# A change to a kernel

A Trainium2 kernel in Tile. Each change is traced through the code before it is run; then its result is given, and at the end why.

## The inputs

From the reference program:

~~~python
kernel_name = 'mk_seq_preln_d1_jaxref_r4_56402a'
_drawn_inputs = setup_inputs
def setup_inputs(seed: int=0):
    np.random.seed(seed)
    _w = jnp.asarray
    def _L0_attn_setup():
        import jax, jax.numpy as jnp
        import numpy as np
        EMBED_DIM = 512
        NUM_HEADS = 32
        HEAD_DIM = EMBED_DIM // NUM_HEADS
        BATCH = 2
        SEQ_LEN = 512
        key = jax.random.key(seed)
        ks = jax.random.split(key, 5)
        scale = 1.0 / np.sqrt(EMBED_DIM)
        x = jax.random.normal(ks[0], (BATCH, SEQ_LEN, EMBED_DIM), dtype=jnp.float32)
        Wq = jax.random.normal(ks[1], (EMBED_DIM, EMBED_DIM), dtype=jnp.float32) * scale
        Wk = jax.random.normal(ks[2], (EMBED_DIM, EMBED_DIM), dtype=jnp.float32) * scale
        Wv = jax.random.normal(ks[3], (EMBED_DIM, EMBED_DIM), dtype=jnp.float32) * scale
        Wo = jax.random.normal(ks[4], (EMBED_DIM, EMBED_DIM), dtype=jnp.float32) * scale
        return {'x': x, 'Wq': Wq, 'Wk': Wk, 'Wv': Wv, 'Wo': Wo}
    _L0_attn_in = _L0_attn_setup()
    def _L0_ffn_setup():
        import jax, jax.numpy as jnp
        import numpy as np
        HIDDEN = 512
        INTER = 1376
        LUT_SIZE = 16
        def _ghost_linear(x, idx, lut):
            w = lut[idx]
            return jnp.einsum('bsh,oh->bso', x, w)
        key = jax.random.key(seed)
        k_x, k_lut, k_g, k_u, k_d = jax.random.split(key, 5)
        x = jax.random.normal(k_x, (2, 1024, HIDDEN), dtype=jnp.float32)
        lut = jax.random.normal(k_lut, (LUT_SIZE,), dtype=jnp.float32) * 0.02
        gate_idx = jax.random.randint(k_g, (INTER, HIDDEN), 0, LUT_SIZE, dtype=jnp.int32)
        up_idx = jax.random.randint(k_u, (INTER, HIDDEN), 0, LUT_SIZE, dtype=jnp.int32)
        down_idx = jax.random.randint(k_d, (HIDDEN, INTER), 0, LUT_SIZE, dtype=jnp.int32)
        return {'x': x, 'lut': lut, 'gate_idx': gate_idx, 'up_idx': up_idx, 'down_idx': down_idx}
    _L0_ffn_in = _L0_ffn_setup()
    _d = {'L0_attn_x': _L0_attn_in['x'], 'L0_attn_Wq': _L0_attn_in['Wq'], 'L0_attn_Wk': _L0_attn_in['Wk'], 'L0_attn_Wv': _L0_attn_in['Wv'], 'L0_attn_Wo': _L0_attn_in['Wo'], 'L0_ffn_lut': _L0_ffn_in['lut'], 'L0_ffn_gate_idx': _L0_ffn_in['gate_idx'], 'L0_ffn_up_idx': _L0_ffn_in['up_idx'], 'L0_ffn_down_idx': _L0_ffn_in['down_idx']}
    _x0 = _d['L0_attn_x']
    _d['L0_attn_x'] = jax.random.normal(jax.random.fold_in(jax.random.key(seed), 1), (2, 2048, 512), dtype=_x0.dtype)
    del _x0
    return _d
def setup_inputs(seed=0):
    import zlib
    import numpy as np
    out = dict(_drawn_inputs(seed))
    spreads = {}
    factors = {}
    for name, (base, spread) in spreads.items():
        noise = np.random.default_rng([zlib.crc32(name.encode()), seed]).standard_normal(out[name].shape)
        drawn = base * np.exp(spread * noise) if base else spread * noise
        out[name] = jnp.asarray(drawn.astype(out[name].dtype))
    for name, factor in factors.items():
        out[name] = (out[name] * factor).astype(out[name].dtype)
    return out
~~~

## The kernel

This version passes the check below. Parts that the changes do not touch are left out, as marked.

~~~python
from contextlib import ExitStack
import concourse.bass as bass
import concourse.tile as tile
from concourse import mybir
from concourse._compat import with_exitstack
from concourse.masks import make_identity
F32 = mybir.dt.float32
BF16 = mybir.dt.bfloat16
I32 = mybir.dt.int32
I16 = mybir.dt.int16
AF = mybir.ActivationFunctionType
ALU = mybir.AluOpType
AX = mybir.AxisListType
ENG = mybir.EngineType
PSUM = bass.MemoryType.PSUM
DRAM = bass.MemoryType.DRAM
P = 128
H = 256
EPS = 1e-5
QK_SCALE = 0.25
@with_exitstack
def tile_attn_ffn(
# ... lines 23 to 34 left out
):
    nc = tc.nc
    B, S, E = x.shape
    KB = E // P
    NLUT = lut.shape[1]
    INTER = down_idx.shape[0]
    J = 4
    CH = J * P
    NCH = B * S // CH
    CPB = S // CH
    NBLK = NCH * J
    NPR = NCH // 2
    FT = [(f, min(P, INTER - f)) for f in range(0, INTER, P)]
    NFT = len(FT)
    NPAIR = NFT // 2
    assert E == 512 and NLUT == 16 and S % CH == 0 and NFT == 2 * NPAIR + 1
    assert B == 2 and NCH == 8
    Q = 32
    xr = x.rearrange("b s e -> (b s) e").rearrange("(c p j) e -> c p j e", p=P, j=J)
# ... lines 54 to 57 left out
    const = ctx.enter_context(tc.tile_pool(name="const", bufs=1))
    small = ctx.enter_context(tc.tile_pool(name="small", bufs=3))
    wdp = ctx.enter_context(tc.tile_pool(name="wdp", bufs=1))
    dram = ctx.enter_context(tc.tile_pool(name="dram", bufs=1, space=DRAM))
    ident = const.tile([P, P], F32, tag="ident", name="ident")
    lut_sb = const.tile([P, NLUT], F32, tag="lut", name="lut_sb")
    lut_x = const.tile([P, NLUT // 2], I32, tag="lutx", name="lut_x")
    eps_sb = const.tile([P, 1], F32, tag="eps", name="eps_sb")
    lut_i = lut_sb.bitcast(I32)
    wd = wdp.tile([P, NFT, E], F32, tag="wd", name="wd")
    nd = dram.tile([NCH, P, KB, J, P], F32, tag="nd", name="nd")
    xnd = dram.tile([NCH, P, KB, J, P], F32, tag="xnd", name="xnd")
    hd = dram.tile([NCH, NFT, P, CH], F32, tag="hd", name="hd")
    keep = tc.alloc_tile_pool(name="keep", bufs=1)
    def room(tag, name):
        return keep.tile([P, J, E], F32, tag=tag, name=name)
    wgu = tc.alloc_tile_pool(name="wgu", bufs=2)
    sums = tc.alloc_tile_pool(name="sums", bufs=10)
    gub = tc.alloc_tile_pool(name="gub", bufs=1, side="right")
    xnp = tc.alloc_tile_pool(name="xnp", bufs=1, side="right")
    def sub(dest, a, b):
        nc.vector.tensor_tensor(dest, a, b, ALU.subtract)
    def add(dest, a, b):
        nc.vector.tensor_tensor(dest, a, b, ALU.add)
    class Norm:
        def __init__(self, c, name, back=None):
            self.name, self.back = f"{name}{c}", back
            if back:
                self.std, self.mean = back.rstd, back.nmr
            self.rstd = const.tile([P, J], F32, tag=f"rstd_{self.name}", name=f"rstd_{self.name}")
            self.nmr = const.tile([P, J], F32, tag=f"nmr_{self.name}", name=f"nmr_{self.name}")
            self.minus, self.scale = -1.0, 1.0
        def stats(self, j, block):
            if j == 0:
                self.mv = small.tile([P, J, 2], F32, tag="mv", name=f"mv_{self.name}")
                self.r0 = small.tile([P, J], F32, tag="r0", name=f"r0_{self.name}")
                self.q = small.tile([P, J], F32, tag="q", name=f"q_{self.name}")
            st = small.tile([P, 6], F32, tag="st", name=f"st_{self.name}_{j}")
            nc.vector.bn_stats(st, block)
            nc.vector.bn_aggr(self.mv[:, j, :], st)
        def sums(self, j, total, block):
            if j == 0:
                self.mv = small.tile([P, J, 2], F32, tag="mv", name=f"mv_{self.name}")
                self.r0 = small.tile([P, J], F32, tag="r0", name=f"r0_{self.name}")
                self.q = small.tile([P, J], F32, tag="q", name=f"q_{self.name}")
            mean, var = self.mv[:, j, 0:1], self.mv[:, j, 1:2]
            junk = xnp.tile([P, E], BF16, tag="junk", name=f"junk_{self.name}_{j}", bufs=1)
            nc.scalar.mul(mean, total, -1.0 / E)
            nc.scalar.activation(junk, block, AF.Square, bias=mean, accum_out=var)
            self.minus, self.scale = 1.0, 1.0 / E
        def sqrt(self, a, b):
            nc.scalar.activation(self.r0[:, a:b], self.mv[:, a:b, 1], AF.Sqrt, bias=eps_sb, scale=self.scale)
        def first(self, block):
            self.xn = xnp.tile([P, KB, 2, P], F32, tag="xn", name=f"xn_{self.name}_0", bufs=2)
            x = block.rearrange("p (i e) -> p i e", i=KB)
            half = KB // 2
            self.rest(0, 1, lambda: nc.vector.tensor_scalar(
                self.xn[:, half:, 0, :], x[:, half:, :], self.mv[:, 0, 0:1], self.rstd[:, 0:1],
                ALU.subtract, ALU.mult,
            ))
            nc.scalar.activation(
                self.xn[:, :half, 0, :], x[:, :half, :], AF.Identity,
                bias=self.nmr[:, 0:1], scale=self.rstd[:, 0:1],
            )
        def rest(self, a, b, between=lambda: None):
            r0, q = self.r0[:, a:b], self.q[:, a:b]
            mean, var = self.mv[:, a:b, 0], self.mv[:, a:b, 1]
# ... lines 125 to 127 left out
            if self.scale != 1.0:
                nc.vector.tensor_scalar_mul(var, var, self.scale)
            stt(q, var, EPS, r0, ALU.add, ALU.mult)
            stt(q, q, -0.5, r0, ALU.mult, ALU.mult)
            stt(rstd, q, 1.5, r0, ALU.add, ALU.mult)
            between()
            stt(nmr, mean, self.minus, rstd, ALU.mult, ALU.mult)
            if self.back:
                nc.vector.reciprocal(self.std[:, a:b], rstd)
                nc.vector.tensor_scalar_mul(self.mean[:, a:b], mean, -self.minus)
        def pair(self, j, block, quarters=False):
            if j % 2 == 0:
                self.xn = xnp.tile([P, KB, 2, P], F32, tag="xn", name=f"xn_{self.name}_{j}", bufs=2)
            to = self.xn[:, :, j % 2, :]
            if quarters:
                to = to.rearrange("p i (m a) -> p m i a", a=Q)
                block = block.rearrange("p (m i a) -> p m i a", i=KB, a=Q)
            else:
                block = block.rearrange("p (i e) -> p i e", i=KB)
            self.normed(j, block, to)
            return self.xn
        def store(self, j, dest):
            if j % 2:
                nc.scalar.dma_start(dest[:, :, j - 1 : j + 1, :], self.xn)
        def undone(self, j, xn, to):
            nc.scalar.activation(
                to.rearrange("p (m i a) -> p i m a", i=KB, a=Q),
                xn.rearrange("p i (m a) -> p i m a", a=Q), AF.Identity,
                bias=self.mean[:, j : j + 1], scale=self.std[:, j : j + 1],
            )
        def normed(self, j, block, to):
            nc.scalar.activation(
                to, block, AF.Identity, bias=self.nmr[:, j : j + 1],
                scale=self.rstd[:, j : j + 1],
            )
    class Job:
        def __init__(self, name, rows, cols, load, dest, after, gate):
            self.name, self.rows, self.cols = name, rows, cols
            self.load, self.dest, self.after, self.gate = load, dest, after, gate
        def fetch(self, queue=nc.gpsimd):
            self.idx = gub.tile([P, 1024], I32, tag="idx", name=f"idx_{self.name}", bufs=2)[
                : self.rows, : self.cols
            ]
            self.load(queue, self.idx)
        def cast(self):
            self.b3 = self.bits("b3", 2)
            nc.scalar.copy(self.b3, self.idx)
        def bits(self, tag, bufs):
            t = gub.tile([P, 1024], I16, tag=tag, name=f"{tag}_{self.name}", bufs=bufs)
            return t[: self.rows, : self.cols]
        def ops(self):
            rows, f, idx, b3 = self.rows, self.cols / 1024, self.idx, self.b3
            vec = nc.vector
            w = self.dest()
            b1, b2 = self.bits("b1", 1), self.bits("b2", 1)
            vec.tensor_scalar(b1, b3, 2, None, ALU.bitwise_and)
            vec.tensor_scalar(b2, b3, 4, None, ALU.bitwise_and)
            yield 0.2 + 0.54 * f
            vec.tensor_scalar(idx, idx, 31, 31, ALU.logical_shift_left, ALU.arith_shift_right)
            yield 0.1 + 0.55 * f
            vec.tensor_scalar(b3, b3, 8, None, ALU.bitwise_and)
            yield 0.1 + 0.27 * f
            masks = [None, b1, b2, b3]
            def pick(level, at, dest):
                if level == 1:
                    k = at // 2
                    vec.tensor_scalar(
                        dest.bitcast(I32), idx, lut_x[:rows, k : k + 1],
                        lut_i[:rows, at : at + 1], ALU.bitwise_and, ALU.bitwise_xor,
                    )
                    yield 0.2 + 0.55 * f
                    return
                yield from pick(level - 1, at, dest)
                half = 1 << (level - 1)
                t = gub.tile(
                    [P, 1024], F32, tag="pick", name=f"{self.name}_{level}_{at}", bufs=3
                )[:rows, : self.cols]
                yield from pick(level - 1, at + half, t)
                vec.copy_predicated(dest, masks[level - 1], t)
                yield 0.1 + 1.17 * f
            yield from pick(4, 0, w)
            yield from self.after()
    gu = {}
    passed = [0]
    def gu_job(f):
        f0, rows = FT[f]
        n = KB * rows
        def load(queue, idx):
            queue.dma_start(idx[:, :n], gate_idx[:, KB * f0 : KB * f0 + n])
            queue.dma_start(idx[:, n:], up_idx[:, KB * f0 : KB * f0 + n])
        def dest():
            gu[f] = {
                "w": wgu.tile([P, 2, KB, P], F32, tag="w", name=f"w_{f}"),
                "s": wgu.tile([P, 3, 2, P], F32, tag="s", name=f"s_{f}"),
            }
            flat = gu[f]["w"].rearrange("p g k r -> p (g k r)")[:, : 2 * n]
            gu[f]["flat"] = flat
            return flat
        def after():
            flat = gu[f]["flat"].rearrange("p (g k r) -> p g k r", g=2, k=KB)
            a11, a12 = flat[:, 0, 0:2, :], flat[:, 0, 2:4, :]
            a21, a22 = flat[:, 1, 0:2, :], flat[:, 1, 2:4, :]
            s1, s2, s4 = (gu[f]["s"][:, q, :, :rows] for q in range(3))
            for op, d, u, v in (
                (add, s1, a21, a22), (sub, s2, s1, a11), (sub, a21, a11, a21), (sub, s4, a12, s2)
            ):
                op(d, u, v)
                yield 0.42
            gu[f].update(
                {"11": a11, "12": a12, "S3": a21, "22": a22, "S1": s1, "S2": s2, "S4": s4}
            )
        return Job(f"gu{f}", P, 2 * n, load, dest, after, lambda: f < 2 + passed[0])
    def down_job(i, n=1):
        f0, rows = FT[i]
        def load(queue, idx):
            queue.dma_start(
                idx.rearrange("p (o e) -> p o e", o=n),
                down_idx[f0 : f0 + n * rows, :].rearrange("(o p) e -> p o e", o=n),
            )
        def dest():
            return wd[:rows, i : i + n, :].rearrange("p o e -> p (o e)")
        return Job(f"wd{i}", rows, n * E, load, dest, lambda: iter(()), lambda: True)
    jobs = [gu_job(0), gu_job(1), down_job(0, 2), down_job(2, 2), down_job(4), gu_job(2)]
    for i in range(5, NFT):
        jobs += [gu_job(i - 2), down_job(i)]
    jobs += [gu_job(f) for f in range(NFT - 2, NFT)]
    def looked_up():
        for i, job in enumerate(jobs):
            while not job.gate():
                yield None
            if i == 0:
                job.cast()
            for k, cost in enumerate(job.ops()):
                yield cost
                if k == 9 and i + 1 < len(jobs):
                    jobs[i + 1].cast()
            if i + 2 < len(jobs):
                jobs[i + 2].fetch()
    lookup = looked_up()
    owed = [0.0]
    def pump(us):
        owed[0] = min(owed[0] + us, 2 * us + 1.0)
        while owed[0] > 0:
            cost = next(lookup, None)
            if cost is None:
                return
            owed[0] -= cost
# ... lines 275 to 279 left out
    for c in range(2, 4):
        nc.sync.dma_start(xc[c], xr[c])
    jobs[0].fetch(nc.sync)
    for c in range(4, NCH):
        nc.sync.dma_start(xc[c], xr[c])
    jobs[1].fetch(nc.sync)
    def load_weight(src, tag, name):
        t = room(tag, name)
        nc.sync.dma_start(t, src.rearrange("(k p) f -> p k f", p=P))
        return t
    nc.gpsimd.memset(eps_sb, EPS)
    make_identity(nc, ident)
    nc.scalar.activation(small.tile([P, 1], F32, tag="warm", name="warm"), eps_sb, AF.Sqrt)
    pps = tc.alloc_tile_pool(name="pps", bufs=1, space=PSUM)
    def bank(name):
        return pps.tile([P, E], F32, tag="ps", name=name, bufs=8)
# ... lines 296 to 304 left out
    STORED = 3
# ... lines 306 to 318 left out
    class Operand(dict):
        def __init__(self, name, todo):
            self.name, self.todo = name, [lambda op=op: op() for op in todo]
        def new(self, tag):
            self[tag] = sums.tile([P, 2, H], F32, tag="e", name=f"{tag}_{self.name}")
            return self[tag]
    def left(t, name, order=("S2", "S4", "S1")):
        a11, a21 = t[:, 0:2, :H], t[:, 0:2, H:]
        a12, a22 = t[:, 2:4, :H], t[:, 2:4, H:]
        def s3():
            for tag in order:
                o.new(tag)
            sub(a21, a11, a21)
            o.update({"11": a11, "12": a12, "22": a22, "S3": a21})
# ... lines 333 to 336 left out
        return o
    def right(t, name, order=("T2", "T4", "T1")):
        b11, b12 = t[:, 0:2, :H], t[:, 0:2, H:]
        b21, b22 = t[:, 2:4, :H], t[:, 2:4, H:]
        def t3():
            for tag in order:
                o.new(tag)
            sub(b12, b22, b12)
            o.update({"11": b11, "21": b21, "22": b22, "T3": b12})
# ... lines 346 to 351 left out
    def gram_out(b):
        gs[b] = room(f"sq{b}", f"g_{b}")
        for i in range(KB):
            nc.scalar.copy(gs[b][:, i, i * P :], gp[b][i][:, i * P :])
    def gram_mirror(b):
        g, copies = gs[b], []
        for m in range(1, KB):
            ps = bank(f"gt_{b}_{m}")
            for i in range(m):
                nc.tensor.transpose(
                    ps[:, i * P : (i + 1) * P], g[:, i, m * P : (m + 1) * P], ident
                )
            copies.append(lambda d=g[:, m, : m * P], u=ps[:, : m * P]: nc.scalar.copy(d, u))
        return copies
    def stats1(c, *js):
        for j in js:
            ln1[c].stats(j, xc[c][:, j, :])
# ... lines 369 to 382 left out
    def second(a):
        stats1(1, a, a + 1)
        ln1[1].sqrt(a, a + 2)
        ln1[1].rest(a, a + 2)
    second(0)
    lut_pairs = lut_i.rearrange("p (k two) -> p k two", two=2)
    ahead = []
    to_store = [divmod(k, J) for k in range(STORED * J)]
    def n_stored():
        c, j = to_store.pop(0)
        t = sums.tile([P, E], F32, tag="e", name=f"n_{c}_{j}")
        ln1[c].normed(j, xc[c][:, j, :], t)
        nc.scalar.dma_start(nd[c][:, :, j, :], t.rearrange("p (i e) -> p i e", i=KB))
    for c in range(1, NCH):
        for j in range(J):
            gram(c, j)
            if c in (CPB - 1, CPB + 1, CPB + 2):
                n_stored()
            if c == 1 and j == 0:
                second(2)
            if c + 1 < NCH and j < 2:
                for i in (2 * j, 2 * j + 1):
                    ln1[c + 1].stats(i, xc[c + 1][:, i, :])
            elif c + 1 < NCH and j == 2:
                ln1[c + 1].sqrt(0, J)
                pump(0.6)
                ln1[c + 1].rest(0, J)
                pump(0.6)
            elif ahead and c > STORED + 2:
                for op in ahead[:4]:
                    op()
                del ahead[:4]
            else:
                pump(1.9)
            if c == 1 and j == 2:
                nc.vector.tensor_tensor(
                    lut_x, lut_pairs[:, :, 0], lut_pairs[:, :, 1], ALU.bitwise_xor
                )
            if c == CPB and j == 1:
                gram_out(0)
            if c == CPB + 1 and j == 3:
                wk_sb = load_weight(wk, "a0", "wk_sb")
                wq_sb = load_weight(wq, "a1", "wq_sb")
                wk_ops = right(wk_sb, "wk")
                ahead += wk_ops.todo
            if c == CPB and j == 3:
                copies = gram_mirror(0)
            if c == CPB + 1 and j == 1:
                for copy in copies:
                    copy()
                g_ops = [left(gs[0], "g_0")]
                ahead += g_ops[0].todo
    class Square:
        def __init__(self, a, b, dest, name):
            self.a, self.b, self.name = a, b, name
            self.c11, self.c12 = dest[:, 0:2, :H], dest[:, 0:2, H:]
            self.c21, self.c22 = dest[:, 2:4, :H], dest[:, 2:4, H:]
        def mm(self, ps, a, b, first):
            for m in range(2):
                for k in range(2):
                    nc.tensor.matmul(
                        ps[:, m, :], self.a[a][:, k, m * P : (m + 1) * P], self.b[b][:, k, :],
                        start=first and m == k == 0, stop=k == 1,
                        skip_group_check=not (first and m == 0),
                    )
        def view(self, tag):
            return bank(f"{tag}_{self.name}").rearrange("p (m h) -> p m h", m=2)
        def a1(self):
            self.u = self.view("ea")
            self.mm(self.u, "11", "11", True)
            nc.scalar.copy(self.c11, self.u)
        def c1(self):
            self.v = self.view("ec")
            self.mm(self.v, "S3", "T3", True)
            nc.scalar.copy(self.c22, self.v)
        def a2(self):
            self.mm(self.u, "S2", "T2", False)
            nc.scalar.copy(self.c21, self.u)
        def b1(self):
            w = self.view("eb")
            self.mm(w, "12", "21", True)
            add(self.c11, w, self.c11)
        def c2(self):
            self.mm(self.v, "22", "T4", False)
            add(self.c21, self.v, self.c21)
        def a3(self):
            self.mm(self.u, "S1", "T1", False)
            add(self.c22, self.u, self.c22)
        def a4(self):
            self.mm(self.u, "S4", "22", False)
            nc.scalar.copy(self.c12, self.u)
    before = [None]
    def square(a, b, dest, name, beside, rate=(0.7,) * 7):
        u = Square(a, b, dest, name)
        last, before[0] = before[0], u
        stages = [u.a1, u.c1, last.a4 if last else lambda: None, u.a2, u.b1, u.c2, u.a3]
        for i, stage in enumerate(stages):
            stage()
            for op in beside.get(i, ()):
                op()
            pump(rate[i])
    class Softmax:
        def __init__(self, a, name):
            self.a, self.name = a, name
            def cols(tag):
                return small.tile([P, KB], F32, tag=tag, name=f"{tag}_{name}")
            self.mx, self.nb, self.sum, self.inv = (cols(t) for t in ("mx", "nb", "sum", "inv"))
        def exp(self, h):
            r = slice(2 * h, 2 * h + 2)
            nc.vector.reduce_max(self.mx[:, r], self.a[:, r, :], axis=AX.X)
            nc.vector.tensor_scalar_mul(self.nb[:, r], self.mx[:, r], -QK_SCALE)
            for m in range(2 * h, 2 * h + 2):
                nc.scalar.activation(
                    self.a[:, m, :], self.a[:, m, :], AF.Exp, bias=self.nb[:, m : m + 1],
                    scale=QK_SCALE, accum_out=self.sum[:, m : m + 1],
                )
        def end(self, h):
            r = slice(2 * h, 2 * h + 2)
            nc.vector.reciprocal(self.inv[:, r], self.sum[:, r])
            for m in range(2 * h, 2 * h + 2):
                nc.scalar.activation(
                    self.a[:, m, :], self.a[:, m, :], AF.Copy, scale=self.inv[:, m : m + 1]
                )
# ... lines 506 to 509 left out
    p1 = [room(f"a{2 + b}", f"p1_{b}") for b in range(B)]
# ... lines 511 to 539 left out
    t1 = [room(f"a{2 + b}", f"t1_{b}") for b in range(B)]
# ... lines 541 to 550 left out
    xb, xs = {}, {}
    def block(k):
        return xc[k // J][:, k % J, :]
    def reload(t, rows, queue):
        rows = rows.rearrange("(t b) i j e -> i b t (j e)", b=Q)
        t = t.rearrange("p t (j e) -> p t (j e)", e=P)
        for i in range(KB):
            queue.dma_start(t[i * Q : (i + 1) * Q], rows[i])
        return t.rearrange("p t (j m a) -> p j m t a", j=J, a=Q)
    def turn(to, t):
        nc.vector.transpose(to.rearrange("p m (t b) -> p m t b", b=Q), t)
    N_AT = ("a0", "a1", "a0", "a1", "a2", "a3", "a1", "a3")
    def n_load(c):
        nls[c] = reload(room(N_AT[c], f"nl_{c}"), nd[c], nc.sync)
    def n_turned(k):
        if k < NBLK:
            nTs[k] = sums.tile([P, KB, P], F32, tag="e", name=f"nT_{k}")
            turn(nTs[k], nls[k // J][:, k % J])
    def y_product(k):
        ys[k] = bank(f"y_{k}")
        m = m_sb[k // (J * CPB)]
        for i in range(KB):
            nc.tensor.matmul(
                ys[k], nTs[k][:, i, :], m[:, i, :], start=(i == 0), stop=(i == KB - 1)
            )
    def added(k):
        c, j = divmod(k, J)
        total = small.tile([P, 1], F32, tag="total", name=f"total_{k}")
        nc.vector.scalar_tensor_tensor(
            block(k), ys[k], 1.0, block(k), ALU.mult, ALU.add, accum_out=total
        )
        ln2[c].sums(j, total, block(k))
        if j == J - 1:
            ln2[c].sqrt(0, J)
    def f_normed(k):
        c, j = divmod(k, J)
        ln2[c].pair(j, block(k), quarters=True)
        ln2[c].store(j, xnd[c])
    def f_place(k):
        c, j = divmod(k, J)
        if j == 0:
            xb[c] = room(f"x{c - 1}" if c else "a0", f"xb_{c}")
        return xb[c][:, :, j * P : (j + 1) * P]
    def f_load(c):
        fls[c] = reload(room(f"x{c}", f"fl_{c}"), xnd[c], nc.gpsimd)
    def f_turned(k):
        turn(f_place(k), fls[k // J][:, k % J])
    def f_sums(p):
        r = {}
        def half(tag, h):
            if tag not in r:
                r[tag] = halves.get(tag)
                if r[tag] is None:
                    r[tag] = halves[tag] = room(tag, f"xT_{tag}")
            return r[tag][:, 2 * h : 2 * h + 2, :]
        t1, t2, t4 = (half(*at) for at in SUMS_AT[p])
# ... lines 607 to 618 left out
    SUMS_AT = [
# ... lines 620 to 624 left out
    LAG = 16
    def side(k):
        if k - 1 < NBLK:
            added(k - 1)
        if 0 <= k - LAG and k < NBLK:
            f_turned(k - LAG)
        if k % J == 1 and 0 <= (k - 5) // J < NCH:
            ln2[(k - 5) // J].rest(0, J)
        if 0 <= k - 6 < NBLK:
            f_normed(k - 6)
        if k % J == 3 and 0 <= (k - 11) // J < NCH:
            f_load((k - 11) // J)
        if 0 <= k - LAG - 2 * J < 4:
            next(f_pairs[0])
    f_pairs = {p: f_sums(p) for p in range(NPR)}
    m_sb = [room(f"sq{b}", f"m_{b}") for b in range(B)]
    square(wv_ops, t1_ops[0], m_sb[0], "m_0", {4: t1_ops[1].todo[:2], 5: t1_ops[1].todo[2:]})
    square(wv_ops, t1_ops[1], m_sb[1], "m_1", {
        0: [lambda: n_load(0)], 4: [lambda: n_turned(0)],
    })
    for k in range(NBLK):
# ... lines 646 to 648 left out
        if k == 0:
            before[0].a4()
            n_turned(1)
            n_load(1)
        else:
            if k % J == 3 and k // J + 2 < NCH:
                n_load(k // J + 2)
            side(k)
        pump(1.4 if k < LAG else 0.7)
    pps.release()
    sums.release()
    ffn = tc.alloc_tile_pool(name="ffn", bufs=1, reuse_waits="tile")
    fps = tc.alloc_tile_pool(name="fps", bufs=1, space=PSUM, reuse_waits="tile")
    def psum(tag, name):
        return fps.tile([P, E], F32, tag=tag, name=name, bufs=2)
    def mm(ps, pairs, first):
        for i, (lhsT, rhs) in enumerate(pairs):
            nc.tensor.matmul(
                ps, lhsT, rhs, start=first and i == 0, stop=i == len(pairs) - 1,
                skip_group_check=not first,
            )
    class GateUp:
        def __init__(self, f, p):
            self.f, self.p, self.rows = f, p, FT[f][1]
            self.name = f"{f}_{p}"
        def pairs(self, a, b):
            return [(gu[self.f][a][:, kk, :], xs[self.p][b][:, kk, :]) for kk in range(2)]
        def view(self, tag):
            return psum(tag, f"{tag}_g_{self.name}")[: self.rows, :]
        def temp(self, tag, bufs=1):
            t = ffn.tile([P, CH], F32, tag=tag, name=f"{tag}_{self.name}", bufs=bufs)
            return t[: self.rows, :]
        def store(self, h, c):
            nc.sync.dma_start(hd[c, self.f, : self.rows, :], h)
        def a1(self):
            self.a = self.view("a")
            mm(self.a, self.pairs("11", "11"), True)
            self.p1 = self.temp("p1")
            nc.scalar.copy(self.p1, self.a)
        def c1(self):
            self.c = self.view("c")
            mm(self.c, self.pairs("S3", "T3"), True)
            self.p7 = self.temp("p7")
            nc.scalar.copy(self.p7, self.c)
        def a2(self):
            mm(self.a, self.pairs("S2", "T2"), False)
            self.u2 = self.temp("u2")
            nc.scalar.copy(self.u2, self.a)
        def c2(self):
            mm(self.c, self.pairs("22", "T4"), False)
            self.c21 = self.temp("c21")
            add(self.c21, self.c, self.u2)
        def b(self):
            b = self.view("b")
            mm(b, self.pairs("12", "21"), True)
            self.h0 = self.temp("h0", 2)
            add(self.h0, b, self.p1)
            nc.scalar.activation(self.h0, self.h0, AF.Silu)
        def a3(self):
            mm(self.a, self.pairs("S1", "T1"), False)
            self.c22 = self.temp("c22")
            add(self.c22, self.a, self.p7)
        def first(self):
            nc.vector.tensor_tensor(self.h0, self.h0, self.c21, ALU.mult)
            self.store(self.h0, 2 * self.p)
        def a4(self):
            mm(self.a, self.pairs("S4", "22"), False)
            self.h1 = self.temp("h1", 2)
            nc.scalar.activation(self.h1, self.a, AF.Silu)
        def end(self):
            nc.vector.tensor_tensor(self.h1, self.h1, self.c22, ALU.mult)
            self.store(self.h1, 2 * self.p + 1)
    class Line:
        def __init__(self, between):
            self.last, self.between = None, between
        def run(self, u, final=False):
            u.a1()
            self.between()
            u.c1()
            self.between()
            last, self.last = self.last, u
            if last is not None:
                last.a4()
                self.between()
            u.a2()
            self.between()
            u.c2()
            if last is not None:
                last.end()
            self.between()
            one, two = (u.a3, u.b) if final else (u.b, u.a3)
            one()
            self.between()
            two()
            u.first()
            self.between()
        def flush(self):
            self.last.a4()
            self.last.end()
            self.last = None
    todo = []
    def between():
        if todo:
            todo.pop(0)()
        else:
            pump(1.0)
    def late(i, turned=(), pair=None):
        def ops():
            if i < 8:
                side(NBLK + i)
            for k in turned:
                f_turned(k)
            if pair is not None:
                next(f_pairs[pair])
        todo.append(ops)
    what = [dict(turned=[k]) for k in range(NBLK - LAG, 5 * J)] + [dict(pair=1)] * 4
    what += [dict(turned=[k]) for k in range(5 * J, 6 * J)] + [dict(pair=2)] * 4
    what += [dict(turned=[k]) for k in range(6 * J, NBLK - 2)]
    what += [dict(turned=[NBLK - 2, NBLK - 1])] + [dict(pair=3)] * 4
    for i, w in enumerate(what):
        late(i, **w)
    wd_ops = []
    hps = {}
    def down_sums(pool):
        ops = []
        for i in range(NPAIR):
            t = pool.tile([P, 3, H], F32, tag=f"t{i}", name=f"dT_{i}")
# ... lines 776 to 786 left out
    class Hidden:
        ROOMS = [("a0", "x0", "a1"), ("a2", "a3", "x3")]
        def __init__(self, c):
            self.c = c
            self.tiles = []
            for i in range(NPAIR):
                h = hps[c % 2].tile([P, 2, CH], F32, tag=f"h{i}", name=f"h_{c}_{i}")
                nc.sync.dma_start(h, hd[c, 2 * i : 2 * i + 2].rearrange("o p t -> p o t"))
                self.tiles.append(h)
        def rest_of(self):
            c, rows = self.c, FT[NFT - 1][1]
            self.hr = hps[c % 2].tile([P, CH], F32, tag="hr", name=f"hr_{c}")[:rows]
            nc.sync.dma_start(self.hr, hd[c, NFT - 1, :rows, :])
# ... lines 800 to 821 left out
    class Down:
        def __init__(self, h, jj):
            self.h, self.c, self.jj, self.name = h, h.c, jj, f"{h.c}_{jj}"
            self.r = []
            if h.c % 2 == 0 and jj == 0:
                for q in range(2):
                    rows_in[q] = room(f"x{1 + q}", f"r_{h.c}_{q}")
            if not normed_in:
                normed_in.append(room("sq0", "xn_back"))
            self.n = [normed_in[0][:, 2 * jj + i, :] for i in range(2)]
            self.n = [t.rearrange("p (i e) -> p i e", i=KB) for t in self.n]
            for i, j in enumerate((jj, 2 + jj)):
                nc.sync.dma_start(self.n[i], xnd[h.c][:, :, j, :])
                self.r.append(rows_in[h.c % 2][:, 2 * jj + i, :])
        def rows(self):
            for i, j in enumerate((self.jj, 2 + self.jj)):
                ln2[self.c].undone(j, self.n[i], self.r[i])
        def at(self, a):
            return a[:, self.jj * P : (self.jj + 1) * P]
        def pairs(self, a, b):
            return [(self.at(self.h.pairs[i][a]), wd_ops[i][b]) for i in range(NPAIR)]
        def rest(self, a, b):
            rows = FT[NFT - 1][1]
            w = wd[:rows, NFT - 1, :]
            return [(self.at(self.h.rest[a]), w[:, :H] if b == "1" else w[:, H:])]
        def view(self, tag):
            return psum(tag, f"{tag}_d_{self.name}")[:, :H]
        def temp(self, tag):
            return dtp.tile([P, H], F32, tag="dt", name=f"{tag}_d_{self.name}")
        def onto(self, r, e, v):
            q = self.r[r][:, e * H : (e + 1) * H]
            add(q, q, v)
        def store_half(self, e):
            o, r = outr[self.c][:, self.jj, :], self.r[0]
            if self.c < NCH - 1 or self.jj == 0:
                if e:
                    nc.sync.dma_start(o, r)
            else:
                nc.sync.dma_start(o[:, e * H : (e + 1) * H], r[:, e * H : (e + 1) * H])
        def a1(self):
            self.a = self.view("a")
            mm(self.a, self.pairs("11", "11"), True)
            p1 = self.temp("p1")
            nc.scalar.copy(p1, self.a)
            self.onto(0, 0, p1)
        def c1(self):
            self.cc = self.view("c")
            mm(self.cc, self.pairs("S3", "T3"), True)
            p7 = self.temp("p7")
            nc.scalar.copy(p7, self.cc)
            self.onto(1, 1, p7)
        def a2(self):
            mm(self.a, self.pairs("S2", "T2"), False)
            u2 = self.temp("u2")
            nc.scalar.copy(u2, self.a)
            self.onto(1, 0, u2)
        def c2(self):
            mm(self.cc, self.pairs("22", "T4") + self.rest("2", "1"), False)
            self.onto(1, 0, self.cc)
        def b(self):
            b = self.view("b")
            mm(b, self.pairs("12", "21") + self.rest("1", "1"), True)
            self.onto(0, 0, b)
            self.store_half(0)
        def a3(self):
            mm(self.a, self.pairs("S1", "T1") + self.rest("2", "2"), False)
            self.onto(1, 1, self.a)
            nc.sync.dma_start(outr[self.c][:, 2 + self.jj, :], self.r[1])
        def a4(self):
            mm(self.a, self.pairs("S4", "22") + self.rest("12", "2"), False)
            self.onto(0, 1, self.a)
            self.store_half(1)
        def first(self):
            pass
        def end(self):
            pass
    rows_in, normed_in = {}, []
    def by_two(ops):
        return [
            lambda v=ops[i : i + 2]: [op() for op in v] for i in range(0, len(ops), 2)
        ]
    units = [(0, 0), (1, 0), (0, 1), (0, 2), (0, 3), (1, 1), (1, 2), (1, 3)]
    units += [(f, p) for f in range(2, NFT) for p in range(NPR)]
    line = Line(between)
    for f, p in units:
        while "S4" not in gu[f]:
            next(lookup)
        assert p in xs
        if f == NFT - 1 and p == 0:
            assert not todo and next(lookup, None) is None
            xnp.release()
            gub.release()
            for name in ("hp0", "dT"):
                hps[name] = tc.alloc_tile_pool(
                    name=name, bufs=1, side="right", reuse_waits="tile"
                )
            hps[0] = hps["hp0"]
            h = Hidden(0)
            todo += by_two(down_sums(hps["dT"]))
        if f == NFT - 1 and p == 1:
            h.rest_of()
            todo += by_two(h.sums())
        if f == NFT - 1 and p == 3:
            units = [Down(h, 0)]
        line.run(GateUp(f, p), final=(f, p) == (NFT - 1, NPR - 1))
        if p == NPR - 1:
            passed[0] = f + 1
    for op in todo:
        op()
    todo.clear()
    dtp = hps["dt"] = None
    for c in range(NCH):
        nxt = None
        for jj in range(2):
            if c == 0 and jj == 0:
                units[0].rows()
                line.flush()
                ffn.release()
                wgu.release()
                hps[1] = tc.alloc_tile_pool(name="hp1", bufs=1, reuse_waits="tile")
                dtp = tc.alloc_tile_pool(name="dt", bufs=6, reuse_waits="tile")
            if jj == 0 and c + 1 < NCH:
                nxt = Hidden(c + 1)
                nxt.rest_of()
            u = units.pop(0)
            if jj == 0:
                units.append(Down(h, 1))
            elif nxt is not None:
                units.append(Down(nxt, 0))
                todo += by_two(nxt.sums())
            line.run(u, final=nxt is None and jj == 1)
            if units:
                units[0].rows()
        for op in todo:
            op()
        todo.clear()
        h = nxt
    line.flush()
    for pool in (dtp, hps[1], keep, hps["dT"], hps["hp0"]):
        pool.release()
    fps.release()
_ORDER = ["x", "wq", "wk", "wvT", "wo", "lut", "gate_idx", "up_idx", "down_idx"]
def _by_blocks(idx):
    import numpy as np
    blocks = []
    for f in range(0, idx.shape[0], P):
        b = idx[f : f + P]
        blocks.append(b.reshape(b.shape[0], -1, P).transpose(2, 1, 0).reshape(P, -1))
    return np.ascontiguousarray(np.concatenate(blocks, axis=1))
def kernel(**inputs):
# ... lines 972 to 988 left out
    for name in _ORDER:
        v = np.ascontiguousarray(given[name])
        arrays[f"in_{name}_dram"] = v
        args.append(
            nc.dram_tensor(
# ... lines 994 to 996 left out
    out = nc.dram_tensor("out_0_dram", a["L0_attn_x"].shape, F32, kind="ExternalOutput").ap()
# ... lines 998 to 1002 left out
~~~

## The check

Each version is built for the chip and then run in the instruction-level simulator with its race detector on. The run must end, and the outputs must be finite and agree with the reference within bounds. A version can fail by a data race, a semaphore race, a deadlock, NaN or inf, wrong values, a read of memory that it has not written, or a refusal by the build. The simulator fills memory that was never written with NaN and refuses most reads of bytes that still belong to an earlier tile. Tile gives a tile its slot at its first write; tiles of one tag take their slots in the order in which the code first writes them, while other ready work may be reordered; a deadlock over slots is found when the kernel is built. The race detector takes semaphore waits and drains, with what follows from them, as order. Queue order serves between TensorE's matmuls and transposes, except in the row-tile case below; on another engine it does not order a compute instruction's write after an earlier compute instruction's read, whatever the distance. It also counts as data races, when nothing orders them, two engines on one PSUM bank and 32-partition quadrant, reads included; two matmuls from different row tiles of one tiling mode into one bank and quadrant; and two Pool instructions in which different Q7 cores both read or both write the same 16 partitions, the cores being counted from each operand's start partition. A wait on an engine's compute instruction covers its earlier compute instructions. Most reads of SBUF or PSUM bytes last written under another tensor's name are refused, padding included.

## Change 1, to the kernel above

~~~diff
--- before.py
+++ after.py
@@ -71,7 +71,7 @@
     keep = tc.alloc_tile_pool(name="keep", bufs=1)
     def room(tag, name):
         return keep.tile([P, J, E], F32, tag=tag, name=name)
-    wgu = tc.alloc_tile_pool(name="wgu", bufs=2)
+    wgu = tc.alloc_tile_pool(name="wgu", bufs=1)
     sums = tc.alloc_tile_pool(name="sums", bufs=10)
     gub = tc.alloc_tile_pool(name="gub", bufs=1, side="right")
     xnp = tc.alloc_tile_pool(name="xnp", bufs=1, side="right")
@@ -165,7 +165,7 @@
             self.name, self.rows, self.cols = name, rows, cols
             self.load, self.dest, self.after, self.gate = load, dest, after, gate
         def fetch(self, queue=nc.gpsimd):
-            self.idx = gub.tile([P, 1024], I32, tag="idx", name=f"idx_{self.name}", bufs=2)[
+            self.idx = gub.tile([P, 512], I32, tag="idx", name=f"idx_{self.name}", bufs=2)[
                 : self.rows, : self.cols
             ]
             self.load(queue, self.idx)
@@ -173,7 +173,7 @@
             self.b3 = self.bits("b3", 2)
             nc.scalar.copy(self.b3, self.idx)
         def bits(self, tag, bufs):
-            t = gub.tile([P, 1024], I16, tag=tag, name=f"{tag}_{self.name}", bufs=bufs)
+            t = gub.tile([P, 512], I16, tag=tag, name=f"{tag}_{self.name}", bufs=bufs)
             return t[: self.rows, : self.cols]
         def ops(self):
             rows, f, idx, b3 = self.rows, self.cols / 1024, self.idx, self.b3
@@ -200,57 +200,83 @@
                 yield from pick(level - 1, at, dest)
                 half = 1 << (level - 1)
                 t = gub.tile(
-                    [P, 1024], F32, tag="pick", name=f"{self.name}_{level}_{at}", bufs=3
+                    [P, 512], F32, tag="pick", name=f"{self.name}_{level}_{at}", bufs=3
                 )[:rows, : self.cols]
                 yield from pick(level - 1, at + half, t)
                 vec.copy_predicated(dest, masks[level - 1], t)
                 yield 0.1 + 1.17 * f
             yield from pick(4, 0, w)
             yield from self.after()
-    gu = {}
+    gw, gu = {}, {}
+    l2a, l2b = {}, {}
     passed = [0]
-    def gu_job(f):
+    def gate_job(f):
         f0, rows = FT[f]
         n = KB * rows
         def load(queue, idx):
-            queue.dma_start(idx[:, :n], gate_idx[:, KB * f0 : KB * f0 + n])
-            queue.dma_start(idx[:, n:], up_idx[:, KB * f0 : KB * f0 + n])
+            queue.dma_start(idx, gate_idx[:, KB * f0 : KB * f0 + n])
         def dest():
-            gu[f] = {
-                "w": wgu.tile([P, 2, KB, P], F32, tag="w", name=f"w_{f}"),
-                "s": wgu.tile([P, 3, 2, P], F32, tag="s", name=f"s_{f}"),
-            }
-            flat = gu[f]["w"].rearrange("p g k r -> p (g k r)")[:, : 2 * n]
-            gu[f]["flat"] = flat
-            return flat
+            t = wgu.tile([P, KB, P], F32, tag="wg", name=f"wg_{f}", bufs=3)
+            gw[f] = t.rearrange("p k r -> p (k r)")[:, :n]
+            return gw[f]
         def after():
-            flat = gu[f]["flat"].rearrange("p (g k r) -> p g k r", g=2, k=KB)
-            a11, a12 = flat[:, 0, 0:2, :], flat[:, 0, 2:4, :]
-            a21, a22 = flat[:, 1, 0:2, :], flat[:, 1, 2:4, :]
-            s1, s2, s4 = (gu[f]["s"][:, q, :, :rows] for q in range(3))
-            for op, d, u, v in (
+            gw[f] = gw[f].rearrange("p (k r) -> p k r", k=KB)
+            if f % 2 and f > 1:
+                t = wgu.tile([P, 4, P], F32, tag="l", name=f"l_{f}", bufs=1)
+                a11, a12 = gw[f - 1][:, 2, :], gw[f - 1][:, 3, :]
+                a21, a22 = gw[f][:, 2, :], gw[f][:, 3, :]
+                s1, s2, s3, s4 = (t[:, q, :] for q in range(4))
+                for op, d, u, v in (
+                    (add, s1, a21, a22), (sub, s2, s1, a11), (sub, s3, a11, a21), (sub, s4, a12, s2)
+                ):
+                    op(d, u, v)
+                    yield 0.25
+                l2a[f // 2] = {"22": a22, "S1": s1, "S2": s2, "S3": s3, "S4": s4}
+        return Job(f"g{f}", P, n, load, dest, after, lambda: f < 3 + passed[0])
+    def up_job(f):
+        f0, rows = FT[f]
+        n = KB * rows
+        up = []
+        def load(queue, idx):
+            queue.dma_start(idx, up_idx[:, KB * f0 : KB * f0 + n])
+        def dest():
+            t = wgu.tile([P, KB, P], F32, tag="wu", name=f"wu_{f}", bufs=2)
+            up.append(t.rearrange("p k r -> p (k r)")[:, :n])
+            return up[0]
+        def after():
+            g, u = gw[f], up[0].rearrange("p (k r) -> p k r", k=KB)
+            t = wgu.tile([P, 3, 2, P], F32, tag="s", name=f"s_{f}", bufs=2)
+            a11, a12, a21, a22 = g[:, 0:2, :], g[:, 2:4, :], u[:, 0:2, :], u[:, 2:4, :]
+            s1, s2, s4 = (t[:, q, :, :rows] for q in range(3))
+            for op, d, v, w in (
                 (add, s1, a21, a22), (sub, s2, s1, a11), (sub, a21, a11, a21), (sub, s4, a12, s2)
             ):
-                op(d, u, v)
+                op(d, v, w)
                 yield 0.42
-            gu[f].update(
-                {"11": a11, "12": a12, "S3": a21, "22": a22, "S1": s1, "S2": s2, "S4": s4}
-            )
-        return Job(f"gu{f}", P, 2 * n, load, dest, after, lambda: f < 2 + passed[0])
-    def down_job(i, n=1):
+            gu[f] = {"11": a11, "12": a12, "S3": a21, "22": a22, "S1": s1, "S2": s2, "S4": s4}
+            if f == NFT - 1:
+                t = wgu.tile([P, 4, P], F32, tag="l", name=f"l_{f}", bufs=1)
+                both, minus = t[:, 0, :rows], t[:, 1, :rows]
+                add(both, a12[:, 0, :], a12[:, 1, :])
+                nc.vector.tensor_scalar_mul(minus, a12[:, 0, :], -1.0)
+                yield 0.42
+                gu[f]["both"], gu[f]["minus"] = both, minus
+        return Job(f"u{f}", P, n, load, dest, after, lambda: f < 2 + passed[0])
+    def down_job(i):
         f0, rows = FT[i]
-        def load(queue, idx):
-            queue.dma_start(
-                idx.rearrange("p (o e) -> p o e", o=n),
-                down_idx[f0 : f0 + n * rows, :].rearrange("(o p) e -> p o e", o=n),
-            )
-        def dest():
-            return wd[:rows, i : i + n, :].rearrange("p o e -> p (o e)")
-        return Job(f"wd{i}", rows, n * E, load, dest, lambda: iter(()), lambda: True)
-    jobs = [gu_job(0), gu_job(1), down_job(0, 2), down_job(2, 2), down_job(4), gu_job(2)]
-    for i in range(5, NFT):
-        jobs += [gu_job(i - 2), down_job(i)]
-    jobs += [gu_job(f) for f in range(NFT - 2, NFT)]
+        return Job(
+            f"wd{i}", rows, E, lambda queue, idx: queue.dma_start(idx, down_idx[f0 : f0 + rows, :]),
+            lambda: wd[:rows, i, :], lambda: iter(()), lambda: True,
+        )
+    jobs = [job(f) for f in range(2) for job in (gate_job, up_job)]
+    jobs += [down_job(i) for i in range(6)] + [gate_job(2)]
+    for f in range(2, NFT):
+        jobs.append(up_job(f))
+        if f + 1 < NFT:
+            jobs.append(gate_job(f + 1))
+        if 6 <= f + 3 < NFT:
+            jobs.append(down_job(f + 3))
+    assert len(jobs) == 3 * NFT
     def looked_up():
         for i, job in enumerate(jobs):
             while not job.gate():
@@ -414,7 +440,7 @@
                 del ahead[:4]
             else:
                 pump(1.9)
-            if c == 1 and j == 2:
+            if c == 1 and j == 1:
                 nc.vector.tensor_tensor(
                     lut_x, lut_pairs[:, :, 0], lut_pairs[:, :, 1], ALU.bitwise_xor
                 )
@@ -660,17 +686,29 @@
     ffn = tc.alloc_tile_pool(name="ffn", bufs=1, reuse_waits="tile")
     fps = tc.alloc_tile_pool(name="fps", bufs=1, space=PSUM, reuse_waits="tile")
     def psum(tag, name):
-        return fps.tile([P, E], F32, tag=tag, name=name, bufs=2)
+        return fps.tile([P, E], F32, tag=tag, name=name, bufs=1 if tag in "xy" else 2)
+    def l2_sums(g):
+        x11, x21 = xb[4 * g][:, 2, :], xb[4 * g][:, 3, :]
+        x12, x22 = xb[4 * g + 2][:, 2, :], xb[4 * g + 2][:, 3, :]
+        t = x2p.tile([P, 3, CH], F32, tag=f"l{g}", name=f"l2b_{g}")
+        t1, t2, t4 = (t[:, q, :] for q in range(3))
+        l2b[g] = {"11": x11, "21": x21, "22": x22, "T1": t1, "T2": t2, "T3": x12, "T4": t4}
+        return [
+            lambda: sub(t1, x12, x11), lambda: sub(t2, x22, t1),
+            lambda: sub(x12, x22, x12), lambda: sub(t4, x21, t2),
+        ]
     def mm(ps, pairs, first):
         for i, (lhsT, rhs) in enumerate(pairs):
             nc.tensor.matmul(
                 ps, lhsT, rhs, start=first and i == 0, stop=i == len(pairs) - 1,
                 skip_group_check=not first,
             )
+    two = {}
     class GateUp:
         def __init__(self, f, p):
             self.f, self.p, self.rows = f, p, FT[f][1]
             self.name = f"{f}_{p}"
+            self.role = 2 * (f % 2) + p % 2 if 1 < f < NFT - 1 else None
         def pairs(self, a, b):
             return [(gu[self.f][a][:, kk, :], xs[self.p][b][:, kk, :]) for kk in range(2)]
         def view(self, tag):
@@ -696,20 +734,61 @@
             nc.scalar.copy(self.u2, self.a)
         def c2(self):
             mm(self.c, self.pairs("22", "T4"), False)
-            self.c21 = self.temp("c21")
-            add(self.c21, self.c, self.u2)
+            add(self.u2, self.c, self.u2)
+        def pair(self, a, b):
+            return [(l2a[self.f // 2][a], l2b[self.p // 2][b])]
+        def kept(self, tag):
+            return x2p.tile([P, CH], F32, tag=f"{tag}{self.p // 2}", name=f"{tag}_{self.name}")
+        def extra1(self):
+            if self.role == 1:
+                mm(two["x"], self.pair("S2", "T2"), False)
+                two["r6", self.p // 2] = r6 = self.kept("r6")
+                nc.scalar.copy(r6, two["x"])
+            elif self.role == 2:
+                two["y"] = self.view("y")
+                mm(two["y"], self.pair("S3", "T3"), True)
+                r5 = two["r5", self.p // 2]
+                add(r5, two["y"], r5)
+        def extra2(self):
+            if self.role == 1:
+                mm(two["x"], self.pair("S1", "T1"), False)
+                two["r5", self.p // 2] = r5 = self.kept("r5")
+                nc.scalar.copy(r5, two["x"])
         def b(self):
-            b = self.view("b")
-            mm(b, self.pairs("12", "21"), True)
-            self.h0 = self.temp("h0", 2)
-            add(self.h0, b, self.p1)
-            nc.scalar.activation(self.h0, self.h0, AF.Silu)
+            self.h0 = h0 = self.temp("h0", 2)
+            g = self.p // 2
+            if self.role is None:
+                b = self.view("b")
+                if self.f == NFT - 1 and self.p % 2:
+                    x22, t3 = l2b[g]["22"], l2b[g]["T3"]
+                    w = gu[self.f]
+                    mm(b, [(w["both"], x22), (w["minus"], t3)], True)
+                else:
+                    mm(b, self.pairs("12", "21"), True)
+                add(h0, b, self.p1)
+            elif self.role == 0:
+                two["x"] = self.view("x")
+                mm(two["x"], [(gw[self.f][:, 2, :], l2b[g]["11"])], True)
+                b = self.view("b")
+                mm(b, [(gw[self.f][:, 3, :], l2b[g]["21"])], True)
+                add(h0, two["x"], self.p1)
+                add(h0, b, h0)
+            elif self.role == 1:
+                mm(two["x"], self.pair("S4", "22"), False)
+                add(h0, two["x"], self.p1)
+            elif self.role == 2:
+                mm(two["y"], self.pair("22", "T4"), False)
+                add(h0, two["r6", g], self.p1)
+                add(h0, two["y"], h0)
+            else:
+                add(h0, two["r5", g], self.p1)
+            nc.scalar.activation(h0, h0, AF.Silu)
         def a3(self):
             mm(self.a, self.pairs("S1", "T1"), False)
             self.c22 = self.temp("c22")
             add(self.c22, self.a, self.p7)
         def first(self):
-            nc.vector.tensor_tensor(self.h0, self.h0, self.c21, ALU.mult)
+            nc.vector.tensor_tensor(self.h0, self.h0, self.u2, ALU.mult)
             self.store(self.h0, 2 * self.p)
         def a4(self):
             mm(self.a, self.pairs("S4", "22"), False)
@@ -726,12 +805,14 @@
             self.between()
             u.c1()
             self.between()
+            u.extra1()
             last, self.last = self.last, u
             if last is not None:
                 last.a4()
                 self.between()
             u.a2()
             self.between()
+            u.extra2()
             u.c2()
             if last is not None:
                 last.end()
@@ -893,6 +974,7 @@
             self.store_half(1)
         def first(self):
             pass
+        extra1 = extra2 = first
         def end(self):
             pass
     rows_in, normed_in = {}, []
@@ -904,12 +986,12 @@
     units += [(f, p) for f in range(2, NFT) for p in range(NPR)]
     line = Line(between)
     for f, p in units:
-        while "S4" not in gu[f]:
+        while f not in gu or 1 < f < NFT - 1 and p and f // 2 not in l2a:
             next(lookup)
         assert p in xs
         if f == NFT - 1 and p == 0:
             assert not todo and next(lookup, None) is None
-            xnp.release()
+            x2p.release()
             gub.release()
             for name in ("hp0", "dT"):
                 hps[name] = tc.alloc_tile_pool(
@@ -926,6 +1008,11 @@
         line.run(GateUp(f, p), final=(f, p) == (NFT - 1, NPR - 1))
         if p == NPR - 1:
             passed[0] = f + 1
+        if (f, p) == (1, 1):
+            xnp.release()
+            x2p = tc.alloc_tile_pool(name="x2p", bufs=1, side="right", reuse_waits="tile")
+        if f == 1 and p % 2:
+            todo += l2_sums(p // 2)
     for op in todo:
         op()
     todo.clear()
~~~

### Trace

**Step 1. The hunks.**
1. `wgu` default bufs 2 → 1; every new tile names its own bufs.
2. `idx`, `b1`–`b3`, `pick` shrink to 512 columns.
3. `gu_job` splits into `gate_job` (tag `wg`, 3 slots; tag `l`, 1 slot, for odd f > 1) and `up_job` (`wu` 2, `s` 2, `l` at f = 10). `down_job` covers one tile. New job order.
4. The `lut_x` write moves from (c=1, j=2) to (c=1, j=1).
5. PSUM tags `x`, `y` get one bank each. New `l2_sums` in pool `x2p`.
6. `GateUp`: `role`, `c21` folded into `u2`, `extra1`, `extra2`, new `b`.
7. `Line.run` calls the extras; `Down` has stubs.
8. Unit loop: new wait condition, `xnp` released after unit (1,1), `l2_sums` queued.

Left out: `f_sums`, `SUMS_AT` and `down_sums` in part. Their contents are not guessed.

**Step 2. Shapes and job count.** INTER = 1376, so NFT = 11 and the last tile has 96 rows. n = 4·128 = 512, or 384 at f = 10; `down_job` has cols = 512. All fit. Jobs: 4 + 6 + 1, then ups 2..10 (9), gates 3..10 (8), downs for f+3 in 6..10 (5). Total 33 = 3·NFT, and downs 0..10 are all covered.

**Step 3. Is `lut_x` written before its first read?** At c=1, j=0 and 1 take the stats branch with no pump. j=2 calls `pump(0.6)` twice. In job 0 the yields before `pick` now cost 0.47, 0.375 and 0.235 (f = 0.5). First pump: owed 0.6 → 0.13 → −0.245. Second: 0.355 → 0.12, then the level-1 `pick` reads `lut_x`. The write now stands at j=1, ahead of that read.

**Step 4. PSUM space.** Tags a, b, c at 2 banks, x and y at 1: 8 banks of 8. `"a" in "xy"` is false, so the old tags keep two.

**Step 5. Accumulation across units.** `two["x"]` opens with `start` in role 0 and continues with `first=False` in role 1; `y` opens and ends in role 2. The Trainium skill, "PSUM — Partial Sum Buffer", states that `first_mm` clears bits only in the bank holding the output. Each tile is [P, 512] fp32, a whole bank, so no other group clears x. Reads between matmuls are Tile-ordered on the same tile. For f = 2: x_2_0 is read last in (2,1).b, and x_2_2 is first written in (2,2).b, later in the code. One slot suffices.

**Step 6. Algebra.** A11, A12 = `gw[f-1]` k=2,3; A21, A22 = `gw[f]` k=2,3. B11, B21 = `xb[4g]` k=2,3; B12, B22 = `xb[4g+2]`. In x: P1; then +S2·T2 = U2 (r6); +S1·T1 (r5); +S4·B22 = C12 in role 1 (even f, odd p). In y: P7 = S3·T3, r5 += P7 gives C22 (role 3). y + A22·T4 + r6 gives C21, with t4 = B21 − T2 carrying the sign. Role 0 is P1 + A12·B21. At f = 10, odd p: (a+b)·x22 − a·(x22 − x12) = a·x12 + b·x22. For unit p, b's operand "21" is chunk 2p, k=2:4, which is `xb[4g]` for p = 2g and `xb[4g+2]` for p = 2g+1. The values match.

**Step 7. Is `x12` overwritten too early?** `sub(x12, x22, x12)` overwrites `xb[2][:, 2]` (g=0) or `xb[6][:, 2]`. It is queued after unit (1,1) or (1,3). Units (0,1), (1,1), (0,3), (1,3) have been issued by then. For f ≥ 2, odd p never uses `pairs("12","21")`. T4 of the outer level was formed before `xs[p]` was used. Closed by `if f == 1 and p % 2`.

**Step 8. `todo` timing and the `xnp` release.** `what` has 4+4+4+4+6+1+4 = 27 entries. `between` runs 6 times in the first unit and 7 after: 6, 13, 20, 27, so `todo` is empty after four units. The last `f_normed` (k=31) is in `side(37)`, entry 5, well before (1,1). l2_sums(0) pops in (1,2). l2_sums(1) pops in (2,0), which has g = 0; g = 1 is first used at (2,2).

**Step 9. Gates at build time.** After (1,3), passed = 2. Order after g2: u2, g3, u3, g4, wd6, u4, g5. u2 needs 2 < 4, g3 needs 3 < 5; both open. Unit (2,1) waits for `l2a[1]` from g3, reachable. `l2a[f//2]` is set after the last `yield` of `after`, on the following `next`, which is still inside the wait loop. At f=4, passed = 4, so g5 (5 < 7) is open. At f=3 with p=0, `l2a[1]` exists from (2,1).

**Step 10. Slot reuse under the gates.** `wg`: g(f) takes the slot of g(f−3), open once passed ≥ f−2, after run(f−3, 3). Its `a4` uses S4 in `s` and "22" in `xs`, not `wg`. Fine. `wu`: u(f) opens at passed = f−1, after run(f−2, 3), whose `a4` is issued inside the next unit's run. The VectorE write to the `wu` slot waits for that unit's `c2` on PE, and the write to the `s` slot for its `a4`. Does `a4` need later VectorE work? PE order is a1, c1, extra1, last.a4; for role 2, extra1's y bank needs only earlier reads. The old code had the same gate, and here no VectorE op issued after the write feeds those matmuls.

**Step 11. Tag `l`, one slot.** l_3 is read in (2,1), (2,3) by role 1 and in (3,0), (3,2) by role 2. l_5 is first written in g5's `after`. The gate 5 < 3 + passed opens at passed = 3, before unit (3,0). Can the lookup reach it during (3,0)–(3,2)? Ahead of g5 stand u3, g4, wd6, u4, and u4 needs 4 < 2 + passed, also passed = 3. So at (3,0) the lookup is no further than the start of u4. A job costs 1.08 + 8·0.475 + 7·0.685 = 9.68; u4 adds 4·0.42 = 11.36. g5's `after` begins after 21.0 of cost. Pumps give 1.0 each, 7 per unit, with carried `owed` capped at 3. In (3,2), `extra1` follows pump 16; `b` with `pair("22","T4")` follows pump 20, but "22" is `gw[f]`, not `l`. The last read of l_3 is S3 at pump 16: at most 3 + 15 + 0.7 = 18.7 < 21.0. l_5 is written later in the code. The same holds at f = 5, 7 (u6, g7; u8, g9). l_10 in u10: gate passed = 9, start of (9,0); u10 has f = 0.375, cost 0.82 + 8·0.406 + 7·0.539 + 1.68 = 9.5.

**Step 12. Following l_10.** The order is u9, g10, u10, with no down between (f+3 = 12). u9 opens at passed = 8, g10 at passed = 8. During f = 8 the lookup has 28 pumps for u9 (11.4) and g10 (7.9), after u8, g9, which were allowed at passed = 7: during f = 7, u8 11.4, g9 10.7, and wd10 stands before u8, done earlier or costing 9.7. So g9 ends by (8,1), forced, and u9, g10 end within f = 8's remaining 21+ pumps (19.3). u10 then starts at (9,0) and reaches `add(both, ...)` near pump 7–10, in unit (9,0) or (9,1). l_9 is still to be read in (9,2): `mm(two["y"], self.pair("S3","T3"), True)`.

**Step 13. Is that a cycle?** l_10's first write needs l_9's release, after (9,2).extra1 on PE. VectorE can wait at the `add`, if PE reaches that read without VectorE work written after it. What depends on it: `minus`, `b` of (10,1), (10,3), and the VectorE work written after it, which `manual_schedule` keeps behind it. Does (9,2).extra1 depend on l_10? It needs bank y (freed by (9,0).b's `add`), l_9 and `l2b`. None touches tag `l` after l_10. No PSUM bank that PE needs up to (9,2).extra1 is held by something waiting on it. No cycle; l_9's readers are traced on l_9's own tile.

**Step 14. Forecast.** The riskiest access is `add(both, ...)` into the single `l` slot, issued before l_9's last read. The scheduler assigns slots at first write and VectorE can wait at the `add` while PE goes on to that read, so the build should find an order. SBUF fit of `x2p` (20 KiB) cannot be summed, though `gub` shrinks by about half. A pass is expected, with deadlock the main alternative.

Verdict before the run: it passes the check (chance of passing: 66 in 100).

### Result

The version passed the check.

## Why change 1 passed

A near version read memory that it had not written, or went out of bounds:

~~~text
RuntimeError: Attempt to read data for sbuf tensor lut_x_70 (id: 8) accessed memory that's uninitialized
~~~

From that version to this one:

~~~diff
--- before.py
+++ after.py
@@ -441,5 +441,5 @@
             else:
                 pump(1.9)
-            if c == 1 and j == 2:
+            if c == 1 and j == 1:
                 nc.vector.tensor_tensor(
                     lut_x, lut_pairs[:, :, 0], lut_pairs[:, :, 1], ALU.bitwise_xor
~~~

The easiest place to break was the first read of `lut_x`. The deciding rule comes from the code: `pump` advances `lookup` by cost, and costs scale with `self.cols / 1024`. A read traced ahead of the tile's only write has no writer to wait on.

The two `pump(0.6)` calls at c=1, j=2 stand above the `lut_x` write. The count assumes no `pump` in the left-out lines.

In the original kernel, job 0 had 1024 columns and costs of 0.74 and 0.65. `owed` went 0.6 → −0.14, then 0.46 → −0.19, so `pick` was not reached and a write at `j == 2` was early enough.

After the change, job 0 has 512 columns and costs of 0.47, 0.375 and 0.235. `owed` goes 0.6 → 0.13 → −0.245, then 0.355 → 0.12. One more step issues the level-1 `tensor_scalar` with `lut_x[:rows, k : k + 1]`. The line `if c == 1 and j == 1:` puts the write ahead of it.

The near version kept `j == 2`, and its message reports uninitialized data in `lut_x_70`. The message names no instruction; the reader is likely that first `pick`.

A second risk was `l_10`'s first write into the single `l` slot standing in the code before the last read of `l_9` in unit (9,2). The build found an order. Behaviour on the chip: not run.

The trace in hindsight. Step 3 decided it; its numbers recount.

False steps:
- Step 11, "`b` … follows pump 20": five `between` calls precede `b` in (3,2), so it follows pump 19.
- Step 11, u10 "cost 0.82 … = 9.5": 0.4025 + 0.306 + 0.201 = 0.91, total 9.6.
- Step 12, "pump 7–10, in unit (9,0) or (9,1)": credit after n pumps is at most n + 2, and it must exceed 9.6, so the earliest is pump 8, in (9,1).

Step 3 assumed no `pump` in left-out lines. Steps 6 and 7 rested on the left-out `f_sums`. Step 13 assumed that PE reaches l_9's last read without VectorE work written after the `add`.

The pass settles the slot order for `l`, the fit of `x2p`, and the values, in the simulator.

To carry over. When a change alters the costs by which a generator's instructions are interleaved into a loop, recount where its first read of each setup tile (here `lut_x`) is traced, and check that the write still comes earlier in the code.
